# A change to a kernel

A Trainium2 kernel in raw Bass for eight cores. Each change is traced through the code before it is run; then its result is given, and at the end why.

## The inputs

From the reference program:

~~~python
kernel_name = 'mk_prb_d1_jaxref_1024_3e473a'
def setup_inputs(seed: int = 0):
    np.random.seed(seed)
    _w = jnp.asarray
    def _L0_attn_setup():
        import jax, jax.numpy as jnp
        import numpy as np
        B, N, D = (8, 2048, 1024)
        key = jax.random.key(seed)
        k1, k2, k3, k4 = jax.random.split(key, 4)
        data = jax.random.normal(k1, (B, N, D), dtype=jnp.float32)
        W1 = jax.random.normal(k2, (1, D), dtype=jnp.float32) * 0.02
        b1 = jnp.zeros((D,), dtype=jnp.float32)
        W2 = jax.random.normal(k3, (2 * D, D), dtype=jnp.float32) * 0.02
        return {'data': data, 'W1': W1, 'b1': b1, 'W2': W2}
    _L0_attn_in = _L0_attn_setup()
    def _L0_ffn_setup():
        import jax, jax.numpy as jnp
        import numpy as np
        D_MODEL, D_FF, RANK = (1024, 4096, 256)
        B, S = (4, 4096)
        key = jax.random.key(seed)
        ks = jax.random.split(key, 7)
        return {'x': jax.random.normal(ks[0], (B, S, D_MODEL), dtype=jnp.float32), 'U1': jax.random.normal(ks[1], (D_MODEL, RANK), dtype=jnp.float32) * 0.02, 'V1': jax.random.normal(ks[2], (RANK, D_FF), dtype=jnp.float32) * 0.02, 'b1': jnp.zeros((D_FF,), dtype=jnp.float32), 'U2': jax.random.normal(ks[3], (D_FF, RANK), dtype=jnp.float32) * 0.02, 'V2': jax.random.normal(ks[4], (RANK, D_MODEL), dtype=jnp.float32) * 0.02, 'b2': jnp.zeros((D_MODEL,), dtype=jnp.float32)}
    _L0_ffn_in = _L0_ffn_setup()
    _d = {
        "L0_attn_data": _L0_attn_in["data"],
        "L0_attn_W1": _L0_attn_in["W1"],
        "L0_attn_b1": _L0_attn_in["b1"],
        "L0_attn_W2": _L0_attn_in["W2"],
        "L0_ffn_U1": _L0_ffn_in["U1"],
        "L0_ffn_V1": _L0_ffn_in["V1"],
        "L0_ffn_b1": _L0_ffn_in["b1"],
        "L0_ffn_U2": _L0_ffn_in["U2"],
        "L0_ffn_V2": _L0_ffn_in["V2"],
        "L0_ffn_b2": _L0_ffn_in["b2"],
    }
    _x0 = _d["L0_attn_data"]
    _d["L0_attn_data"] = jax.random.normal(jax.random.fold_in(jax.random.key(seed), 1), (16, 2048, 1024), dtype=_x0.dtype)
    del _x0
    return _d
~~~

## The kernel

This version passes the check below. Parts that the changes do not touch are left out, as marked.

~~~python
import numpy as np
import ml_dtypes
import concourse.bass as bass
import concourse.mybir as mybir
from contextlib import ExitStack
from concourse.bass_utils import run_bass_kernel_spmd
from concourse.alu_op_type import AluOpType
F32 = mybir.dt.float32
BF16 = mybir.dt.bfloat16
I32 = mybir.dt.int32
AFT = mybir.ActivationFunctionType
AX = mybir.AxisListType
MUL, ADD, SUB, MAX, MIN = (AluOpType.mult, AluOpType.add, AluOpType.subtract,
                           AluOpType.max, AluOpType.min)
NB = 2
SEQ = 2048
D = 1024
DC = 8
# ... lines 19 to 25 stand in the diff
    for b in range(NB):
        order += [("sim", b, i, k) for i in range(16) for k in range(i // 4 + 1)]
        order += [("P", b, t, rc) for t in range(NT) for rc in range(2)]
        for t in range(NT):
            order += [("H", b, t, fc) for fc in range(32)]
            order += [("out", b, i, h) for i in range(4 * t, 4 * t + 4) for h in range(2)]
    at, freed, before = {}, [0] * 4, [None] * 4
    for n, key in enumerate(order):
        bank = n % 4
        at[key] = (bank, n // 4 + 1, before[bank])
        if key[0] == "out":
            _, b, i, h = key
            before[bank] = ("out", 2 * (16 * b + i) + h + 1)
        else:
# ... lines 40 to 52 stand in the diff
    es = ExitStack()
    x = nc.dram_tensor("x", [NB, SEQ, D], F32, kind="ExternalInput")
    W1 = nc.dram_tensor("W1", [128, 8], F32, kind="ExternalInput")
    b1 = nc.dram_tensor("b1", [128, 8], F32, kind="ExternalInput")
    W2 = nc.dram_tensor("W2", [2 * D, D], F32, kind="ExternalInput")
    U1 = nc.dram_tensor("U1", [D, 256], F32, kind="ExternalInput")
    V1 = nc.dram_tensor("V1", [256, 4096], F32, kind="ExternalInput")
    fb1 = nc.dram_tensor("fb1", [128, 32], F32, kind="ExternalInput")
    U2 = nc.dram_tensor("U2", [4096, 256], F32, kind="ExternalInput")
    V2 = nc.dram_tensor("V2", [256, D], F32, kind="ExternalInput")
    b2 = nc.dram_tensor("b2", [1, D], F32, kind="ExternalInput")
    idb = nc.dram_tensor("idb", [128, 128], BF16, kind="ExternalInput")
    out = nc.dram_tensor("out", [NB, SEQ, D], F32, kind="ExternalOutput")
    def sb(name, shape, dt=F32):
        return es.enter_context(nc.sbuf_tensor(name, shape, dt))
    def ps(name, shape, dt=F32):
        return es.enter_context(nc.psum_tensor(name, shape, dt))
    def sem(name):
        return es.enter_context(nc.semaphore("sem_" + name))
    w2sb = sb("w2sb", [128, 16 * 1024], BF16)
    u1sb = sb("u1sb", [128, 8 * 256], BF16)
    v1sb = sb("v1sb", [128, 2 * 4096], BF16)
    u2sb = sb("u2sb", [128, 32 * 256], BF16)
# ... lines 76 to 78 left out
    cf = sb("cf", [128, 8 * 512], BF16)
    xntok = [sb(f"xntok{i}", [128, 1024], BF16) for i in range(2)]
    hb = sb("hb", [128, 4 * 512], BF16)
    pT = [sb(f"pT{i}", [128, 2 * 512], BF16) for i in range(4)]
    b2b = sb("b2b", [128, 1024])
    bc = sb("bc", [128, 2048])
    identbf = sb("identbf", [128, 128], BF16)
    onesf = sb("onesf", [128, 128])
    w1c = sb("w1c", [128, 8])
    b1c = sb("b1c", [128, 8])
    fb1c = sb("fb1c", [128, 32])
    bnout = sb("bnout", [128, 4 * 12])
    mv = [sb(f"mv{i}", [128, 16 * 2]) for i in range(2)]
    a2 = sb("a2", [128, 32])
    i2 = sb("i2", [128, 32])
    y2 = sb("y2", [128, 32])
# ... lines 95 to 109 stand in the diff
    sbank = [ps(f"s{i}", [128, 512]) for i in range(4)]
    qbank = [ps(f"q{i}", [128, 512]) for i in range(2)]
    tbank = [ps(f"tb{i}", [128, 512]) for i in range(2)]
    tbf = [t[:, :].bitcast(BF16) for t in tbank]
# ... lines 114 to 117 left out
    u1_in = sem("u1_in")
    v1_in = sem("v1_in")
    u2_in = sem("u2_in")
    w2_in = sem("w2_in")
# ... lines 122 to 128 left out
    r_done = sem("r_done")
    stat_done = [sem(f"stat_done{i}") for i in range(2)]
    r_split = [sem(f"r_split{i}") for i in range(2)]
    rb_full = sem("rb_full")
    rb_copied = sem("rb_copied")
    xn_full = [sem(f"xn_full{i}") for i in range(2)]
    tb_full = [sem(f"tb_full{i}") for i in range(2)]
# ... lines 136 to 145 stand in the diff
    ln_done = sem("ln_done")
    cf_done = sem("cf_done")
    q_full = [sem(f"q_full{i}") for i in range(2)]
    qc_done = [sem(f"qc_done{i}") for i in range(2)]
    res_ready = sem("res_ready")
    out_done = sem("out_done")
    st_done = [sem(f"st_done{i}") for i in range(4)]
    p_split = sem("p_split")
    mean_minus = sem("mean_minus")
    last_stored = sem("last_stored")
    R = ring_table()
    CH = chunk_numbers()
# ... lines 158 to 169 stand in the diff
        return bank
    u1v = U1.rearrange("(c p) r -> p c r", p=128)
    v1v = V1.rearrange("(c p) f -> p c f", p=128)
    u2v = U2.rearrange("(c p) r -> p c r", p=128)
    v2v = V2.rearrange("(c p) d -> p c d", p=128)
    w2v = W2.rearrange("(c p) d -> p c d", p=128)
    b2bc, _ = bass.broadcast_tensor_aps(b2[0:1, :], b2b[:, :])
    def res_slot(n):
        return 2 + n % 4
# ... lines 179 to 184 stand in the diff
            else:
                e.wait_ge(st_done[n % 4], 16 * (n // 4))
            tile_in(n // 16, n % 16, res_slot(n))
        for i in range(16):
            if i >= 12:
                e.wait_ge(xn_full[0], i - 12 + 1)
            tile_in(0, i, i % 12)
        for dst, src in ((w1c, W1), (b1c, b1), (fb1c, fb1)):
            e.dma_start(out=dst[:, :], in_=src[:, :]).then_inc(const_in, 16)
# ... lines 194 to 196 left out
        for g in range(4):
            for j in range(4):
                if g == 0 and j < 2:
                    e.wait_ge(xn_full[0], 16)
                elif j < 2:
                    e.wait_ge(xn_full[1], 4 * g - 2 + j + 1)
                else:
# ... lines 204 to 215 stand in the diff
        for h in range(2):
            e.wait_ge(out_done, 63 + h)
            e.dma_start(out=out[1, 15 * 128:16 * 128, h * 512:(h + 1) * 512],
                        in_=slots[res_slot(31)][:, h * 512:(h + 1) * 512]).then_inc(last_stored, 16)
        e.wait_ge(last_stored, 32)
    def tensor_program(e):
        def transposes(b, i):
            src, bank = xntok[i % 2], i % 2
            e.wait_ge(xn_full[b], i + 1)
            if tb_use(b, i) > 1:
                e.wait_ge(tb_free[bank], tb_use(b, i) - 1)
            for dc in range(DC):
                ins = e.transpose(tbf[bank][:, dc * 128:(dc + 1) * 128],
# ... lines 229 to 263 stand in the diff
                g = i // 4
# ... lines 265 to 275 stand in the diff
                    bank = R[key][0]
                    freed_before(e, key)
                    w = 512 if k < g else (s_ + 1) * 128
                    other = slot_of(b, k)
                    for dc in range(DC):
                        ins = e.matmul(sbank[bank][:, 0:w],
                                       own[:, dc * 512 + s_ * 128:dc * 512 + (s_ + 1) * 128],
# ... lines 283 to 295 stand in the diff
            freed_before(e, key)
            src = slot_of(b, t)
            for dc in range(DC):
# ... lines 299 to 307 stand in the diff
            freed_before(e, key)
            for rc in range(2):
                ins = e.matmul(sbank[bank][:, :], v1sb[:, rc * 4096 + fc * 128:rc * 4096 + (fc + 1) * 128],
                               pT[t][:, rc * 512:(rc + 1) * 512], start=(rc == 0), stop=(rc == 1))
            ins.then_inc(s_full[bank], 1)
        def q_add(b, t, fc):
            bank = R["H", b, t, fc][0]
            e.wait_ge(s_free[bank], hidden_freed[b, t, fc])
            for rc in range(2):
                ins = e.matmul(qbank[rc][:, :], u2sb[:, fc * 256 + rc * 128:fc * 256 + (rc + 1) * 128],
                               hbf[fc % 4][:, :], start=(fc == 0), stop=(fc == 31))
                if fc == 31:
                    ins.then_inc(q_full[rc], 1)
        def ffn(b, t):
            for rc in range(2):
                bank = R["P", b, t, rc][0]
                e.wait_ge(s_free[bank], project_freed[b, t, rc])
            if b == 0 and t == 0:
                e.wait_ge(v1_in, 64)
            for fc in range(LAG):
                hidden(b, t, fc)
            for fc in range(32):
                if fc + LAG < 32:
                    hidden(b, t, fc + LAG)
                if fc == 0:
                    if t == 0:
                        e.wait_ge(cb_copied, 2 * b + 2)
                        if b == 0:
                            e.wait_ge(u2_in, 64)
                    else:
# ... lines 338 to 344 stand in the diff
            bank, s_, src = R[key][0], i % 4, slot_of(b, t)
            freed_before(e, key)
            for dc in range(DC):
                e.matmul(sbank[bank][:, :], src[:, dc * 512 + s_ * 128:dc * 512 + (s_ + 1) * 128],
                         w2sb[:, dc * 1024 + h * 512:dc * 1024 + h * 512 + 512],
                         start=(dc == 0), stop=False)
        def out_ranks(b, t, i, h):
            bank, s_ = R["out", b, i, h][0], i % 4
            for rc in range(2):
                e.matmul(sbank[bank][:, :], qT[:, rc * 512 + s_ * 128:rc * 512 + (s_ + 1) * 128],
                         v2sb[:, rc * 1024 + h * 512:rc * 1024 + h * 512 + 512],
                         start=False, stop=False)
        def out_counters(b, t, i, h, dcs):
            bank, s_ = R["out", b, i, h][0], i % 4
            for dc in dcs:
                ins = e.matmul(sbank[bank][:, :], cf[:, dc * 512 + s_ * 128:dc * 512 + (s_ + 1) * 128],
                               w2sb[:, (8 + dc) * 1024 + h * 512:(8 + dc) * 1024 + h * 512 + 512],
                               start=False, stop=(dc == DC - 1))
            if dcs[-1] == DC - 1:
                ins.then_inc(s_full[bank], 1)
        def out_group(b, t):
# ... lines 366 to 374 stand in the diff
                out_ranks(b, t, i, h)
            for q in range(4):
                e.wait_ge(cf_done, 4 * (4 * b + t) + q + 1)
                for i, h in first:
                    out_counters(b, t, i, h, (2 * q, 2 * q + 1))
            for i in (4 * t + 2, 4 * t + 3):
                for h in range(2):
# ... lines 382 to 423 stand in the diff
        bank = R[key][0]
        count[bank] += 1
        {"sim": sims_freed, "P": project_freed, "H": hidden_freed}[key[0]][key[1:]] = count[bank]
    def vector_program(e):
        ncol = 0
        def after(ins):
            nonlocal ncol
            ncol += 1
            ins.then_inc(v_col, 1)
            return ncol
        def settle(ins):
            e.wait_ge(v_col, after(ins))
        def stats(b, i, slot, full):
# ... lines 437 to 439 left out
            settle(e.bn_stats(o[:, 6:12], slots[slot][:, 512:1024]))
            e.bn_aggr(mv[b][:, 2 * i:2 * i + 2], o).then_inc(bn_done[b], 1)
        def columns(v, j0, j1, half):
            return v[:, 16 * half + j0:16 * half + j1]
        def moments(b, j0, j1):
            m2 = mv[b][:, :].rearrange("p (i s) -> p i s", s=2)
            return m2[:, j0:j1, 0], m2[:, j0:j1, 1]
        def scale_square(n):
            j0, j1 = SCALES[n]
            _, var = moments(0, j0, j1)
            e.wait_ge(bn_done[0], j1)
# ... lines 451 to 457 stand in the diff
                                          in1=columns(i2, j0, j1, 0), op0=MAX, op1=MUL))
            e.reciprocal(columns(i2, j0, j1, 1), columns(a2, j0, j1, 1)).then_inc(r_square, 1)
        def column_math(t):
            j0, j1 = 4 * t, 4 * t + 4
            mean, var = moments(1, j0, j1)
            u, sq, ru = columns(a2, j0, j1, 0), columns(a2, j0, j1, 1), columns(i2, j0, j1, 0)
            ab, ib, yb_, tb_, nb_ = [v[:, :].rearrange("p (s i) -> p s i", s=2)[:, :, j0:j1]
                                     for v in (a2, i2, y2, t2, nr[1])]
            e.wait_ge(bn_done[1], j1)
            settle(e.tensor_scalar(out=u, in0=var, scalar1=1e-5, scalar2=None, op0=ADD))
            settle(e.reciprocal(ru, u))
            settle(e.tensor_tensor(out=t2[:, j0:j1], in0=var, in1=ru, op=MUL))
# ... lines 470 to 481 left out
            invs, r = columns(nr[1], j0, j1, 0), columns(nr[1], j0, j1, 1)
            e.scalar_tensor_tensor(out=biasn[1][:, j0:j1], in0=mean, scalar=-1.0, in1=invs,
                                   op0=MUL, op1=MUL).then_inc(stat_done[1], 1)
            split2(r, rcol[:, j0:j1, 0], rcol[:, j0:j1, 1]).then_inc(r_split[1], 1)
        def split2(src, hi, lo):
            settle(e.tensor_copy(hi, src))
            return e.tensor_tensor(out=lo, in0=src, in1=hi, op=SUB)
        def sim_row(b, i):
            g = i // 4
            for k in range(g + 1):
                bank = bank_full(e, ("sim", b, i, k))
# ... lines 493 to 517 stand in the diff
            for j in range(2):
                dc = 2 * q + j
                ins = e.tensor_scalar(out=z32[q][:, j * 512:(j + 1) * 512], in0=bc[:, t * 512:(t + 1) * 512],
                                      scalar1=w1c[:, dc:dc + 1], scalar2=b1c[:, dc:dc + 1], op0=MUL, op1=ADD)
            settle(ins)
            settle(e.tensor_copy(zb[q], z32[q]))
            e.tensor_scalar(out=z32[q], in0=z32[q], scalar1=ZCAP, scalar2=None, op0=MIN).then_inc(z_ready, 1)
        def soft_out(b, t, q):
            e.wait_ge(ln_done, 4 * (4 * b + t) + q + 1)
            c = cf[:, q * 1024:(q + 1) * 1024]
            e.tensor_tensor(out=c, in0=c, in1=zb[q], op=MAX).then_inc(cf_done, 1)
        def normalise(i):
            j = i % 4
# ... lines 531 to 537 stand in the diff
            g, j = i // 4, i % 4
            return 16 * (2 + 4 * g + (2 if again else 0) + j // 2 + 1)
        def out_tile(b, i):
            n = 16 * b + i
            e.wait_ge(res_ready, n + 1)
            for h in range(2):
                bank = bank_full(e, ("out", b, i, h))
                dst = slots[res_slot(n)][:, h * 512:(h + 1) * 512]
# ... lines 546 to 558 stand in the diff
        for b in range(NB):
            if b == 0:
                for i in range(4):
                    tile_stats(i)
# ... lines 563 to 613 stand in the diff
                for q in range(4):
                    soft_in(b, t, q)
# ... lines 616 to 622 left out
                e.tensor_copy(qT[:, 0:512], qbank[0][:, :]).then_inc(qc_done[0], 1)
# ... lines 624 to 630 left out
    def scalar_program(e):
        def transposed(b, i):
            bank, s_ = i % 2, i % 4
            e.wait_ge(tb_full[bank], tb_use(b, i))
            dst = slot_of(b, i // 4)[:, :].rearrange("p (c f) -> p c f", c=8)
            e.copy(dst[:, :, s_ * 128:(s_ + 1) * 128],
                   tbf[bank].rearrange("p (c f) -> p c f", c=8)).then_inc(tb_free[bank], 1)
        def inv_root(n):
            j0, j1 = SCALES[n]
            e.wait_ge(inv_square, n + 1)
# ... lines 641 to 647 stand in the diff
            if i >= 2:
# ... lines 649 to 658 stand in the diff
                e.copy(pT[t][:, rc * 512:(rc + 1) * 512], sbank[bank][:, :]).then_inc(s_free[bank], 1)
        def soft(b, t, q):
            n = 4 * (4 * b + t) + q
            e.wait_ge(z_ready, n + 1)
            e.activation(out=z32[q], in_=z32[q], func=AFT.Exp).then_inc(exp_done, 1)
            e.wait_ge(exp_done, n + 1)
            e.activation(out=cf[:, q * 1024:(q + 1) * 1024], in_=z32[q], func=AFT.Ln,
                         bias=1.0).then_inc(ln_done, 1)
        def gelu_table():
            e.activation(out=tiny[:, 1:2], in_=tiny[:, 0:1], func=AFT.Gelu_apprx_tanh)
        e.dma_start(out=identbf[:, :], in_=idb[:, :]).then_inc(ident_in, 16)
# ... lines 670 to 673 left out
        inv_root(1)
        normalise(1)
        inv_root(2)
        transposed(0, 0)
        normalise(2)
        inv_root(3)
        transposed(0, 1)
        normalise(3)
        r_root(0)
        transposed(0, 2)
# ... lines 684 to 730 stand in the diff
                                 bias=fb1c[:, fc:fc + 1]).then_inc(s_free[bank], 1)
                e.wait_ge(q_full[1], 4 * b + t + 1)
# ... lines 733 to 742 stand in the diff
            m2 = mv[0][:, :].rearrange("p (i s) -> p i s", s=2)
            minus = biasn[0][:, j0:j1]
            e.wait_ge(bn_done[0], j1)
            e.tensor_scalar(out=minus, in0=m2[:, j0:j1, 0], scalar1=-1.0, scalar2=None,
                            op0=MUL).then_inc(mean_minus, 1)
            e.wait_ge(mean_minus, n + 1)
# ... lines 749 to 762 stand in the diff
        bias(4)
# ... lines 764 to 786 stand in the diff
            e.wait_ge(x_full[slot], 16 * ((2 if slot < 4 else 1) + n // 4 + 1))
            e.tensor_tensor(out=slots[slot], in0=slots[slot], in1=b2b[:, :], op=ADD).then_inc(res_ready, 1)
        add_b2(0)
        add_b2(1)
        for n in range(31):
            if n + 2 < 32:
                add_b2(n + 2)
# ... lines 794 to 799 stand in the diff
        @block.tensor
        def _(e):
            tensor_program(e)
        @block.vector
        def _(e):
            vector_program(e)
        @block.scalar
        def _(e):
            scalar_program(e)
        @block.gpsimd
        def _(e):
            gpsimd_program(e)
        @block.sync
        def _(e):
# ... lines 814 to 840 left out
~~~

## The check

Each version is built for the chip and then run in the instruction-level simulator with its race detector on. The run must end, and the outputs must be finite and agree with the reference within bounds. A version can fail by a data race, a semaphore race, a deadlock, NaN or inf, wrong values, a read of memory that it has not written, or a refusal by the build. The simulator fills memory that was never written with NaN and refuses most reads of bytes that still belong to an earlier tile.

## Change 1, to the kernel above

~~~diff
--- before.py
+++ after.py
@@ -19,7 +19,8 @@
 NT = 4
 LAG = 3
 ZCAP = 30.0
-SCALES = ((0, 1), (1, 2), (2, 3), (3, 4), (4, 6), (6, 8), (8, 10), (10, 12), (12, 14), (14, 16))
+SCALES = ((0, 1), (1, 2), (2, 3), (3, 4), (4, 5), (5, 6), (6, 8), (8, 10), (10, 12), (12, 14), (14, 16))
+FACTORS = ((0, 4), (4, 6), (6, 8), (8, 12), (12, 16))
 VAR_MIN = 1e-5 * 1e-12 / D / (1.0 - 1e-12 / D)
 def ring_table():
     order = []
@@ -40,13 +41,17 @@
             freed[bank] += 1
             before[bank] = ("s_free", freed[bank])
     return at
+def below_width(i, k):
+    return 512 if k < i // 4 else (i % 4) * 128
 def chunk_numbers():
-    at, n = {}, 0
+    at, n, m, upto = {}, 0, 0, []
     for b in range(NB):
         for i in range(16):
             for k in range(i // 4 + 1):
-                at[b, i, k] = n
-                n += 1
+                has = below_width(i, k) > 0
+                at[b, i, k] = (n, m if has else None, upto[n - 4] if n >= 4 else 0)
+                n, m = n + 1, m + has
+                upto.append(m)
     return at
 def build_program():
     nc = bass.Bass("TRN2", target_bir_lowering=False)
@@ -95,15 +100,15 @@
     t2 = sb("t2", [128, 32])
     nr = [sb(f"nr{i}", [128, 32]) for i in range(2)]
     biasn = [sb(f"biasn{i}", [128, 16]) for i in range(2)]
-    rpad = sb("rpad", [128, 96 + 16 * 128], BF16)
+    rs = sb("rs", [128, 32], BF16)
+    scaled = [sb(f"scaled{i}", [128, 512]) for i in range(4)]
     cpart = sb("cpart", [128, 64])
     csum = sb("csum", [128, 16])
-    c2 = sb("c2", [128, 16 * 2], BF16)
     tiny = sb("tiny", [128, 2])
-    rcol = rpad[:, 96:96 + 2048].rearrange("p (i w) -> p i w", w=128)
+    rcol = rs[:, :].rearrange("p (i s) -> p i s", s=2)
+    acc = cf[:, :].bitcast(F32)
     hbf = [hb[:, i * 512:(i + 1) * 512] for i in range(4)]
     qT = hb[:, 0:1024]
-    crows = hb[:, 1024:2048].bitcast(F32)
     slots = [stage[:, i * 1024:(i + 1) * 1024] for i in range(12)]
     z32 = [slots[6 + q] for q in range(4)]
     zb = [stage[:, (10 * 2 + q) * 512:(10 * 2 + q + 1) * 512].bitcast(BF16) for q in range(4)]
@@ -136,10 +141,13 @@
     tb_free = [sem(f"tb_free{i}") for i in range(2)]
     s_full = [sem(f"s_full{i}") for i in range(4)]
     s_free = [sem(f"s_free{i}") for i in range(4)]
-    c_split = sem("c_split")
-    strips_full = sem("strips_full")
-    strips_copied = sem("strips_copied")
+    acc_zero = sem("acc_zero")
+    scale_done = sem("scale_done")
+    acc_done = sem("acc_done")
+    row_done = sem("row_done")
+    diag_done = sem("diag_done")
     cb_full = [sem(f"cb_full{i}") for i in range(2)]
+    turned = [sem(f"turned{i}") for i in range(2)]
     cb_copied = sem("cb_copied")
     z_ready = sem("z_ready")
     exp_done = sem("exp_done")
@@ -158,12 +166,13 @@
     def slot_of(b, g):
         return xT[(4 * b + g) % 5]
     def tb_use(b, i):
-        return 9 * b + i // 2 + 1
+        assert b == 0
+        return i // 2 + 1
     def freed_before(e, key):
-        _, _, prev = R[key]
+        bank, _, prev = R[key]
         if prev is not None:
             what, value = prev
-            e.wait_ge(out_done if what == "out" else s_free[R[key][0]], value)
+            e.wait_ge(out_done if what == "out" else s_free[bank], value)
     def bank_full(e, key):
         bank, n, _ = R[key]
         e.wait_ge(s_full[bank], n)
@@ -179,6 +188,14 @@
     def sync_program(e):
         def tile_in(b, i, slot):
             e.dma_start(out=slots[slot], in_=x[b, i * 128:(i + 1) * 128, :]).then_inc(x_full[slot], 16)
+        def turn(i):
+            e.wait_ge(xn_full[1], i + 1)
+            if i % 4 == 0 and i > 0:
+                e.wait_ge(out_done, 2 * i)
+            s_ = i % 4
+            dst = slot_of(1, i // 4)[:, :].rearrange("p (c f) -> p c f", c=8)
+            e.dma_start_transpose(out=dst[:, :, s_ * 128:(s_ + 1) * 128],
+                                  in_=xntok[i % 2][:, :]).then_inc(turned[i % 2], 16)
         def residual(n):
             if n < 4:
                 e.wait_ge(xn_full[0], 16)
@@ -204,12 +221,17 @@
                     e.wait_ge(bn_done[1], 4 * g + j - 2 + 1)
                 tile_in(1, 4 * g + j, j % 2)
             for j in range(4):
+                if j == 2:
+                    turn(4 * g)
+                    turn(4 * g + 1)
                 if j < 2:
                     e.wait_ge(bn_done[1], 4 * g + j + 2 + 1)
                 else:
                     e.wait_ge(xn_full[1], 4 * g + j - 2 + 1)
                 tile_in(1, 4 * g + j, j % 2)
             for n in range(4 * g + 4, 4 * g + 8):
+                if n < 4 * g + 6:
+                    turn(n - 2)
                 residual(n)
         for n in range(20, 32):
             residual(n)
@@ -229,35 +251,19 @@
                                   src[:, dc * 128:(dc + 1) * 128], identbf[:, :])
             ins.then_inc(tb_full[bank], 1)
         def r_rows(b, m):
+            j0, j1 = FACTORS[m] if b == 0 else (4 * m, 4 * m + 4)
             e.wait_ge(r_split[b], m + 1)
-            if 4 * b + m > 0:
-                e.wait_ge(rb_copied, 4 * b + m)
+            if 5 * b + m > 0:
+                e.wait_ge(rb_copied, 5 * b + m)
             if b == 1:
                 e.wait_ge(qc_done[1], m + 1)
-            for j in range(4):
-                at = 96 + 128 * (4 * m + j)
+            for j in range(j0, j1):
                 for s in range(2):
-                    ins = e.matmul(qbank[1][:, j * 128:(j + 1) * 128],
-                                   rpad[:, at + s:at + s + 1].to_broadcast([128, 128]),
+                    ins = e.matmul(qbank[1][:, (j - j0) * 128:(j - j0 + 1) * 128],
+                                   rs[:, 2 * j + s:2 * j + s + 1].to_broadcast([128, 128]),
                                    identbf[:, :], start=(s == 0), stop=(s == 1))
             ins.then_inc(rb_full, 1)
-        def column_sum(b, i, k, last):
-            bank, _, _ = R["sim", b, i, k]
-            e.wait_ge(s_free[bank], sims_freed[b, i, k])
-            w = 512 if k < i // 4 else (i % 4) * 128
-            at = 96 + 128 * i - 32 * k
-            e.matmul(qbank[0][:, 0:w], rpad[:, at:at + 128],
-                     hbf[CH[b, i, k] % 4][:, 0:w], start=(i == 1), stop=last,
-                     skip_group_check=True)
-        def row_sums(b, g):
-            e.wait_ge(c_split, 4 * b + g + 1)
-            for jj in range(4):
-                ins = e.matmul(qbank[0][32 * g:32 * g + 2, jj * 128:(jj + 1) * 128],
-                               c2[:, 2 * (4 * g + jj):2 * (4 * g + jj) + 2], identbf[:, :],
-                               start=False, stop=(g == 3 and jj == 3), skip_group_check=True)
-            return ins
         def sims(b):
-            pend = []
             if b == 0:
                 transposes(0, 0)
             for i in range(16):
@@ -265,11 +271,11 @@
                 if b == 0:
                     if i < 15:
                         transposes(0, i + 1)
-                    if i in (2, 5, 8, 11):
-                        r_rows(0, i // 3)
-                e.wait_ge(tb_free[i % 2], tb_use(b, i))
-                if b == 1 and i == 0:
-                    e.wait_ge(qc_done[0], 4)
+                    if i in (3, 5, 7, 9, 13):
+                        r_rows(0, (3, 5, 7, 9, 13).index(i))
+                    e.wait_ge(tb_free[i % 2], tb_use(b, i))
+                else:
+                    e.wait_ge(turned[i % 2], 16 * (i // 2 + 1))
                 own, s_ = slot_of(b, g), i % 4
                 for k in range(g + 1):
                     key = ("sim", b, i, k)
@@ -283,13 +289,6 @@
                                        other[:, dc * 512:dc * 512 + w],
                                        start=(dc == 0), stop=(dc == DC - 1))
                     ins.then_inc(s_full[bank], 1)
-                    if len(pend) == 2:
-                        column_sum(b, *pend.pop(0), False)
-                    if k < g or s_ > 0:
-                        pend.append((i, k))
-                if s_ == 1 and g > 0:
-                    row_sums(b, g - 1)
-            return pend
         def project(b, t, rc):
             key = ("P", b, t, rc)
             bank = R[key][0]
@@ -299,9 +298,17 @@
                 ins = e.matmul(sbank[bank][:, :], u1sb[:, dc * 256 + rc * 128:dc * 256 + (rc + 1) * 128],
                                src[:, dc * 512:(dc + 1) * 512], start=(dc == 0), stop=(dc == DC - 1))
             ins.then_inc(s_full[bank], 1)
-        def spread(b, g, dst, done):
-            e.matmul(dst[:, :], onesf[32 * g:32 * g + 2, :], crows[32 * g:32 * g + 2, :],
-                     start=True, stop=True).then_inc(done, 1)
+        def spread(b, k):
+            if k < 2:
+                if b == 1:
+                    e.wait_ge(qc_done[0], 4)
+                e.wait_ge(rb_copied, 5 if b == 0 else 9)
+            else:
+                e.wait_ge(tb_free[k - 2], 8 + b)
+            e.wait_ge(diag_done, 4 * b + k + 1)
+            dst, done = ((qbank[0], cb_full[0]), (qbank[1], cb_full[1]),
+                         (tbank[0], tb_full[0]), (tbank[1], tb_full[1]))[k]
+            e.matmul(dst[:, :], onesf[:, :], acc[:, k * 512:(k + 1) * 512], start=True, stop=True).then_inc(done, 1)
         def hidden(b, t, fc):
             key = ("H", b, t, fc)
             bank = R[key][0]
@@ -338,7 +345,7 @@
                         e.wait_ge(qc_done[0], 4 * b + t)
                         e.wait_ge(qc_done[1], 4 * b + t)
                         if b == 0:
-                            e.wait_ge(rb_copied, 4 + t)
+                            e.wait_ge(rb_copied, 5 + t)
                 q_add(b, t, fc)
         def out_tokens(b, t, i, h):
             key = ("out", b, i, h)
@@ -366,9 +373,6 @@
             first = [(i, h) for i in (4 * t, 4 * t + 1) for h in range(2)]
             for i, h in first:
                 out_tokens(b, t, i, h)
-            if b == 0:
-                transposes(1, 4 * t)
-                transposes(1, 4 * t + 1)
             e.wait_ge(qc_done[0], 4 * b + t + 1)
             e.wait_ge(qc_done[1], 4 * b + t + 1)
             for i, h in first:
@@ -382,42 +386,32 @@
                     out_tokens(b, t, i, h)
                     out_ranks(b, t, i, h)
                     out_counters(b, t, i, h, range(DC))
-                    if b == 0 and h == 0:
-                        transposes(1, i)
             if b == 0:
                 r_rows(1, t)
         e.wait_ge(ident_in, 16)
         e.wait_ge(set_done, 1)
         for b in range(NB):
-            pend = sims(b)
+            sims(b)
             if b == 0:
                 e.wait_ge(u1_in, 16)
-            project(b, 0, 0)
-            for i, k in pend:
-                column_sum(b, i, k, True)
-            project(b, 0, 1)
-            row_sums(b, 3).then_inc(strips_full, 1)
-            project(b, 1, 0)
-            project(b, 1, 1)
-            e.wait_ge(strips_copied, b + 1)
-            e.wait_ge(rb_copied, 4 * b + 4)
-            spread(b, 0, qbank[1], cb_full[0])
-            project(b, 2, 0)
-            e.wait_ge(tb_free[0], tb_use(b, 14))
-            spread(b, 1, tbank[0], tb_full[0])
-            e.wait_ge(tb_free[1], tb_use(b, 15))
-            spread(b, 2, tbank[1], tb_full[1])
-            project(b, 2, 1)
-            e.wait_ge(cb_copied, 2 * b + 1)
-            spread(b, 3, qbank[1], cb_full[1])
-            project(b, 3, 0)
-            project(b, 3, 1)
+            for t in range(NT):
+                project(b, t, 0)
+                project(b, t, 1)
+                if t in (1, 2):
+                    spread(b, 2 * t - 2)
+                    spread(b, 2 * t - 1)
             for t in range(NT):
                 ffn(b, t)
                 if b == 0 and t == 0:
                     e.wait_ge(w2_in, 128)
                     e.wait_ge(v2_in, 16)
                 out_group(b, t)
+    acc_before, last_add = {}, {}
+    for (b, i, k), (_, n, _) in CH.items():
+        if n is not None:
+            if (b, k) in last_add:
+                acc_before[b, i, k] = last_add[b, k]
+            last_add[b, k] = n + 1
     sims_freed, project_freed, hidden_freed = {}, {}, {}
     count = [0] * 4
     for key in sorted((k for k in R if k[0] != "out"), key=lambda k: (R[k][1], R[k][0])):
@@ -451,7 +445,7 @@
             settle(e.tensor_scalar(out=columns(a2, j0, j1, 0), in0=var, scalar1=1e-5, scalar2=None, op0=ADD))
             e.reciprocal(columns(i2, j0, j1, 0), columns(a2, j0, j1, 0)).then_inc(inv_square, 1)
         def r_squared(m):
-            j0, j1 = 4 * m, 4 * m + 4
+            j0, j1 = FACTORS[m]
             _, var = moments(0, j0, j1)
             e.wait_ge(inv_square, next(n for n, (_, k) in enumerate(SCALES) if k == j1) + 1)
             settle(e.scalar_tensor_tensor(out=columns(a2, j0, j1, 1), in0=var, scalar=VAR_MIN,
@@ -493,25 +487,42 @@
                 w = 512 if k < g else (i % 4 + 1) * 128
                 if k == g:
                     e.wait_ge(rb_copied, copied_for(b, i))
-                e.scalar_tensor_tensor(out=hbf[CH[b, i, k] % 4][:, 0:w], in0=sbank[bank][:, 0:w], scalar=0.0,
+                n, _, before = CH[b, i, k]
+                if before:
+                    e.wait_ge(scale_done, before)
+                e.scalar_tensor_tensor(out=hbf[n % 4][:, 0:w], in0=sbank[bank][:, 0:w], scalar=0.0,
                                        in1=bc[:, k * 512:k * 512 + w], op0=MAX, op1=MUL,
                                        accum_out=cpart[:, 4 * i + k:4 * i + k + 1]).then_inc(s_free[bank], 1)
         def copied_for(b, i):
-            return 8 if b == 1 else i // 4 + 1
-        def counter_part(b, g):
-            cs = csum[:, 4 * g:4 * g + 4]
+            return 9 if b == 1 else next(m for m, (_, j1) in enumerate(FACTORS) if i < j1) + 1
+        def row_total(b, g):
             bank = R["sim", b, 4 * g + 3, g][0]
             e.wait_ge(s_free[bank], sims_freed[b, 4 * g + 3, g])
-            settle(e.tensor_reduce(out=cs, in_=cpart[:, 16 * g:16 * g + 16].rearrange("p (i k) -> p i k", k=4),
-                                   op=ADD, axis=AX.X))
-            settle(e.tensor_tensor(out=cs, in0=cs, in1=nr[b][:, 16 + 4 * g:16 + 4 * g + 4], op=MUL))
-            c = c2[:, 8 * g:8 * g + 8].rearrange("p (i s) -> p i s", s=2)
-            split2(cs, c[:, :, 0], c[:, :, 1]).then_inc(c_split, 1)
+            e.tensor_reduce(out=csum[:, 4 * g:4 * g + 4], in_=cpart[:, 16 * g:16 * g + 16].rearrange(
+                "p (i k) -> p i k", k=4), op=ADD, axis=AX.X).then_inc(row_done, 1)
+        def row_counters(b):
+            e.wait_ge(row_done, 4 * b + 4)
+            settle(e.tensor_tensor(out=csum[:, :], in0=csum[:, :], in1=columns(nr[b], 0, 16, 1), op=MUL))
+        def diagonal(b, k):
+            e.wait_ge(acc_done, CH[b, 15, k][1] + 1)
+            for j in range(4 * k, 4 * k + 4):
+                part = acc[:, j * 128:(j + 1) * 128]
+                ins = e.scalar_tensor_tensor(out=part, in0=identbf[:, :], scalar=csum[:, j:j + 1], in1=part,
+                                             op0=MUL, op1=ADD)
+            ins.then_inc(diag_done, 1)
+        def counters(b, k):
+            part = bc[:, k * 512:(k + 1) * 512]
+            if k < 2:
+                e.wait_ge(cb_full[k], b + 1)
+                e.tensor_copy(part, qbank[k][:, :]).then_inc(cb_copied, 1)
+            else:
+                e.wait_ge(tb_full[k - 2], 9 + b)
+                e.tensor_copy(part, tbank[k - 2][:, :]).then_inc(tb_free[k - 2], 1)
         def soft_in(b, t, q):
-            if t in (0, 3):
-                e.wait_ge(cb_copied, 2 * b + (1 if t == 0 else 2))
+            if t < 2:
+                e.wait_ge(cb_copied, 2 * b + t + 1)
             else:
-                e.wait_ge(tb_free[t - 1], 9 * b + 9)
+                e.wait_ge(tb_free[t - 2], 9 + b)
             n = 4 * (4 * b + t) + q
             if n >= 4:
                 e.wait_ge(ln_done, n - 3)
@@ -531,7 +542,10 @@
             slot = j % 2
             e.wait_ge(x_full[slot], loads_before(i, True))
             e.wait_ge(stat_done[1], i // 4 + 1)
-            e.wait_ge(tb_full[i % 2], tb_use(1, i - 2) if i >= 2 else tb_use(0, 14 + i))
+            if i >= 2:
+                e.wait_ge(turned[i % 2], 16 * (i // 2))
+            else:
+                e.wait_ge(tb_full[i], tb_use(0, 14 + i))
             e.tensor_scalar(out=xntok[i % 2][:, :], in0=slots[slot], scalar1=nr[1][:, i:i + 1],
                             scalar2=biasn[1][:, i:i + 1], op0=MUL, op1=ADD).then_inc(xn_full[1], 1)
         def loads_before(i, again):
@@ -546,13 +560,6 @@
                 e.tensor_tensor(out=dst, in0=sbank[bank][:, :], in1=dst, op=ADD).then_inc(out_done, 1)
         def tile_stats(i):
             stats(0, i, i % 12, 16 * (i // 12 + 1))
-        def bc_copy(b, g):
-            if g in (0, 3):
-                e.wait_ge(cb_full[g // 3], b + 1)
-                e.tensor_copy(bc[:, g * 512:(g + 1) * 512], qbank[1][:, :]).then_inc(cb_copied, 1)
-            else:
-                e.wait_ge(tb_full[g - 1], 9 * b + 9)
-                e.tensor_copy(bc[:, g * 512:(g + 1) * 512], tbank[g - 1][:, :]).then_inc(tb_free[g - 1], 1)
         e.memset(onesf[:, :], 1.0)
         e.memset(cpart[:, :], 0.0).then_inc(set_done, 1)
         e.wait_ge(set_done, 1)
@@ -563,51 +570,51 @@
                     scale_square(i)
                 r_squared(0)
                 tile_stats(4)
+                scale_square(4)
                 tile_stats(5)
-                scale_square(4)
+                scale_square(5)
+                r_squared(1)
+                tile_stats(6)
                 sim_row(0, 0)
                 sim_row(0, 1)
-                tile_stats(6)
+                sim_row(0, 2)
                 tile_stats(7)
-                scale_square(5)
-                r_squared(1)
-                sim_row(0, 2)
+                scale_square(6)
+                r_squared(2)
                 sim_row(0, 3)
+                sim_row(0, 4)
                 tile_stats(8)
                 tile_stats(9)
-                scale_square(6)
-                sim_row(0, 4)
-                counter_part(0, 0)
+                scale_square(7)
+                sim_row(0, 5)
                 tile_stats(10)
+                sim_row(0, 6)
                 tile_stats(11)
-                scale_square(7)
-                r_squared(2)
-                sim_row(0, 5)
-                sim_row(0, 6)
+                scale_square(8)
+                r_squared(3)
+                sim_row(0, 7)
                 tile_stats(12)
+                sim_row(0, 8)
                 tile_stats(13)
-                scale_square(8)
-                sim_row(0, 7)
-                sim_row(0, 8)
-                counter_part(0, 1)
+                scale_square(9)
+                sim_row(0, 9)
                 tile_stats(14)
                 tile_stats(15)
-                scale_square(9)
-                r_squared(3)
-                for i in range(9, 16):
+                scale_square(10)
+                r_squared(4)
+                for i in range(10, 16):
                     sim_row(0, i)
-                    if i == 12:
-                        counter_part(0, 2)
             else:
+                e.memset(acc, 0.0).then_inc(acc_zero, 1)
                 for i in range(16):
                     sim_row(1, i)
-                    if i in (4, 8, 12):
-                        counter_part(1, i // 4 - 1)
-            counter_part(b, 3)
-            e.wait_ge(strips_full, b + 1)
-            e.tensor_copy(crows[:, :], qbank[0][:, :]).then_inc(strips_copied, 1)
             for g in range(4):
-                bc_copy(b, g)
+                row_total(b, g)
+            row_counters(b)
+            for k in range(4):
+                diagonal(b, k)
+            for k in range(4):
+                counters(b, k)
             if b == 0:
                 e.wait_ge(const_in, 48)
             for t in range(NT):
@@ -641,7 +648,8 @@
             e.activation(out=nr[0][:, j0:j1], in_=i2[:, j0:j1], func=AFT.Sqrt).then_inc(inv_done, 1)
         def r_root(m):
             e.wait_ge(r_square, m + 1)
-            e.activation(out=nr[0][:, 16 + 4 * m:20 + 4 * m], in_=i2[:, 16 + 4 * m:20 + 4 * m], func=AFT.Sqrt,
+            j0, j1 = FACTORS[m]
+            e.activation(out=nr[0][:, 16 + j0:16 + j1], in_=i2[:, 16 + j0:16 + j1], func=AFT.Sqrt,
                          scale=1.0 / D).then_inc(r_done, 1)
         def normalise(i):
             e.wait_ge(stat_done[0], next(n for n, (j0, j1) in enumerate(SCALES) if i < j1) + 1)
@@ -649,10 +657,22 @@
                 e.wait_ge(tb_full[i % 2], tb_use(0, i - 2))
             e.activation(out=xntok[i % 2][:, :], in_=slots[i % 12], func=AFT.Identity,
                          scale=nr[0][:, i:i + 1], bias=biasn[0][:, i:i + 1]).then_inc(xn_full[0], 1)
-        def r_copy(n):
-            e.wait_ge(rb_full, n + 1)
-            m = n % 4
-            e.copy(bc[:, m * 512:(m + 1) * 512], qbank[1][:, :]).then_inc(rb_copied, 1)
+        def r_copy(b, m):
+            j0, j1 = FACTORS[m] if b == 0 else (4 * m, 4 * m + 4)
+            e.wait_ge(rb_full, 5 * b + m + 1)
+            e.copy(bc[:, j0 * 128:j1 * 128], qbank[1][:, 0:(j1 - j0) * 128]).then_inc(rb_copied, 1)
+        def below(b, i):
+            if b == 0:
+                e.wait_ge(r_done, next(m for m, (_, j1) in enumerate(FACTORS) if i < j1) + 1)
+            for k in range(i // 4 + 1):
+                w = below_width(i, k)
+                if w:
+                    chunk, n, _ = CH[b, i, k]
+                    if n >= 4:
+                        e.wait_ge(acc_done, n - 3)
+                    e.wait_ge(s_free[R["sim", b, i, k][0]], sims_freed[b, i, k])
+                    e.activation(out=scaled[n % 4][:, 0:w], in_=hbf[chunk % 4][:, 0:w], func=AFT.Copy,
+                                 scale=nr[b][:, 16 + i:17 + i]).then_inc(scale_done, 1)
         def projected(b, t):
             for rc in range(2):
                 bank = bank_full(e, ("P", b, t, rc))
@@ -684,47 +704,69 @@
         inv_root(4)
         normalise(4)
         transposed(0, 3)
-        r_copy(0)
+        inv_root(5)
+        r_copy(0, 0)
         normalise(5)
         transposed(0, 4)
-        inv_root(5)
+        r_root(1)
+        below(0, 1)
+        below(0, 2)
+        transposed(0, 5)
+        inv_root(6)
         normalise(6)
-        r_root(1)
-        transposed(0, 5)
+        r_copy(0, 1)
+        below(0, 3)
+        below(0, 4)
+        r_root(2)
+        transposed(0, 6)
         normalise(7)
-        r_copy(1)
-        transposed(0, 6)
-        inv_root(6)
+        below(0, 5)
+        r_copy(0, 2)
+        transposed(0, 7)
+        inv_root(7)
         normalise(8)
-        transposed(0, 7)
+        below(0, 6)
+        transposed(0, 8)
         normalise(9)
-        transposed(0, 8)
-        inv_root(7)
+        below(0, 7)
+        r_root(3)
+        transposed(0, 9)
+        inv_root(8)
         normalise(10)
-        r_root(2)
-        transposed(0, 9)
-        r_copy(2)
+        below(0, 8)
+        transposed(0, 10)
+        r_copy(0, 3)
         normalise(11)
-        transposed(0, 10)
-        inv_root(8)
+        below(0, 9)
+        transposed(0, 11)
+        inv_root(9)
         normalise(12)
-        transposed(0, 11)
+        below(0, 10)
+        transposed(0, 12)
         normalise(13)
-        transposed(0, 12)
-        inv_root(9)
-        r_root(3)
+        below(0, 11)
+        transposed(0, 13)
+        inv_root(10)
+        r_root(4)
         normalise(14)
-        r_copy(3)
-        transposed(0, 13)
+        below(0, 12)
+        transposed(0, 14)
         normalise(15)
-        transposed(0, 14)
+        r_copy(0, 4)
+        below(0, 13)
         transposed(0, 15)
+        below(0, 14)
+        below(0, 15)
+        gelu_table()
         e.wait_ge(const_in, 48)
         for b in range(NB):
+            if b == 1:
+                e.wait_ge(r_split[1], 4)
+                for i in range(16):
+                    below(1, i)
             for t in range(NT):
                 projected(b, t)
             for t in range(NT):
-                gelu_table()
                 for fc in range(32):
                     bank = bank_full(e, ("H", b, t, fc))
                     e.activation(out=hbf[fc % 4][:, :], in_=sbank[bank][:, :], func=AFT.Gelu_apprx_tanh,
@@ -733,10 +775,10 @@
                 e.copy(qT[:, 512:1024], qbank[1][:, :]).then_inc(qc_done[1], 1)
                 for q in range(4):
                     soft(b, t, q)
+                if 4 * b + t < 7:
+                    gelu_table()
                 if b == 0:
-                    for i in range(4 * t, 4 * t + 4):
-                        transposed(1, i)
-                    r_copy(4 + t)
+                    r_copy(1, t)
     def gpsimd_program(e):
         def bias(n):
             j0, j1 = SCALES[n]
@@ -749,14 +791,37 @@
             e.wait_ge(inv_done, n + 1)
             e.tensor_tensor(out=minus, in0=minus, in1=nr[0][:, j0:j1], op=MUL).then_inc(stat_done[0], 1)
         def r_parts(m):
-            j0, j1 = 4 * m, 4 * m + 4
+            j0, j1 = FACTORS[m]
             r = nr[0][:, 16 + j0:16 + j1]
             e.wait_ge(r_done, m + 1)
             e.tensor_copy(rcol[:, j0:j1, 0], r).then_inc(p_split, 1)
-            e.wait_ge(p_split, m + 2)
+            e.wait_ge(p_split, m + 1)
             e.tensor_tensor(out=rcol[:, j0:j1, 1], in0=r, in1=rcol[:, j0:j1, 0], op=SUB).then_inc(r_split[0], 1)
-        e.memset(rpad[:, :], 0.0).then_inc(p_split, 1)
-        e.wait_ge(p_split, 1)
+        def add_below(b, i):
+            if i == 1:
+                e.wait_ge(acc_zero, b + 1)
+            for k in range(i // 4 + 1):
+                w = below_width(i, k)
+                if w:
+                    n = CH[b, i, k][1]
+                    e.wait_ge(scale_done, n + 1)
+                    part = acc[:, k * 512:k * 512 + w]
+                    if (b, i, k) in acc_before:
+                        e.wait_ge(acc_done, acc_before[b, i, k])
+                    e.tensor_tensor(out=part, in0=part, in1=scaled[n % 4][:, 0:w], op=ADD).then_inc(acc_done, 1)
+        def load_u1():
+            e.dma_start(out=u1sb[:, :].rearrange("p (c r) -> p c r", c=8), in_=u1v).then_inc(u1_in, 16)
+        def load_v1(j):
+            c, hh = j // 2, j % 2
+            e.dma_start(out=v1sb[:, c * 4096 + hh * 2048:c * 4096 + (hh + 1) * 2048],
+                        in_=v1v[:, c, hh * 2048:(hh + 1) * 2048]).then_inc(v1_in, 16)
+        def load_u2(j):
+            e.dma_start(out=u2sb[:, j * 2048:(j + 1) * 2048].rearrange("p (c r) -> p c r", c=8),
+                        in_=u2v[:, 8 * j:8 * (j + 1), :]).then_inc(u2_in, 16)
+        def load_w2(j):
+            e.dma_start(out=w2sb[:, j * 2048:(j + 1) * 2048].rearrange("p (c r) -> p c r", c=2),
+                        in_=w2v[:, 2 * j:2 * (j + 1), :]).then_inc(w2_in, 16)
+        e.memset(acc, 0.0).then_inc(acc_zero, 1)
         for n in range(4):
             bias(n)
         r_parts(0)
@@ -764,23 +829,46 @@
         bias(5)
         r_parts(1)
         bias(6)
+        add_below(0, 1)
+        add_below(0, 2)
+        add_below(0, 3)
+        r_parts(2)
+        add_below(0, 4)
+        load_u1()
         bias(7)
-        r_parts(2)
-        e.dma_start(out=u1sb[:, :].rearrange("p (c r) -> p c r", c=8), in_=u1v).then_inc(u1_in, 16)
-        for j in range(4):
-            c, hh = j // 2, j % 2
-            e.dma_start(out=v1sb[:, c * 4096 + hh * 2048:c * 4096 + (hh + 1) * 2048],
-                        in_=v1v[:, c, hh * 2048:(hh + 1) * 2048]).then_inc(v1_in, 16)
+        add_below(0, 5)
+        load_v1(0)
+        load_v1(1)
+        add_below(0, 6)
+        load_v1(2)
+        load_v1(3)
+        add_below(0, 7)
+        r_parts(3)
         bias(8)
-        for j in range(4):
-            e.dma_start(out=u2sb[:, j * 2048:(j + 1) * 2048].rearrange("p (c r) -> p c r", c=8),
-                        in_=u2v[:, 8 * j:8 * (j + 1), :]).then_inc(u2_in, 16)
+        add_below(0, 8)
+        load_u2(0)
+        load_u2(1)
+        add_below(0, 9)
         bias(9)
-        r_parts(3)
-        for j in range(8):
-            e.dma_start(out=w2sb[:, j * 2048:(j + 1) * 2048].rearrange("p (c r) -> p c r", c=2),
-                        in_=w2v[:, 2 * j:2 * (j + 1), :]).then_inc(w2_in, 16)
+        load_u2(2)
+        load_u2(3)
+        add_below(0, 10)
+        load_w2(0)
+        load_w2(1)
+        add_below(0, 11)
+        bias(10)
+        r_parts(4)
+        load_w2(2)
+        load_w2(3)
+        add_below(0, 12)
+        load_w2(4)
+        load_w2(5)
+        add_below(0, 13)
+        load_w2(6)
+        load_w2(7)
+        add_below(0, 14)
         e.dma_start(out=v2sb[:, :].rearrange("p (c r) -> p c r", c=2), in_=v2v).then_inc(v2_in, 16)
+        add_below(0, 15)
         e.wait_ge(b2_in, 16)
         def add_b2(n):
             slot = res_slot(n)
@@ -794,6 +882,9 @@
             e.wait_ge(out_done, 2 * (n + 1))
             e.dma_start(out=out[n // 16, (n % 16) * 128:(n % 16 + 1) * 128, :],
                         in_=slots[res_slot(n)]).then_inc(st_done[n % 4], 16)
+            if n == 15:
+                for i in range(1, 16):
+                    add_below(1, i)
         for k in range(4):
             e.wait_ge(st_done[k], 16 * (7 if k == 3 else 8))
     with nc.Block() as block:
~~~

### Trace

1. Hunks in diff order.
- Constants: `SCALES` has 11 entries; `FACTORS` has 5 groups (0,4),(4,6),(6,8),(8,12),(12,16).
- `CH` becomes (chunk, scaled index or None, scale count to await).
- Buffers: `rs`, four `scaled` and `acc` (fp32 view of `cf`) replace `rpad`, `c2` and `crows`.
- Semaphores: `acc_zero`, `scale_done`, `acc_done`, `row_done`, `diag_done` and `turned` are new.
- Sync: `turn(i)` transposes batch 1 by DMA into `xT`.
- Tensor: `r_rows` goes by `FACTORS`, at i in (3,5,7,9,13); `column_sum` and `row_sums` go; `spread` sums `acc` into q0, q1, tb0, tb1.
- Vector: `row_total`, `row_counters`, `diagonal`, `counters`, with a new order of stats and rows.
- Scalar: `below`, `r_copy(b, m)` and a new hand-written order.
- GpSimd: `add_below`, split loads, batch 1 adds after store 15.

2. `CH` by hand. i=0 has width 0, giving (0, None, 0). i=1,2,3 give scaled indices 0,1,2; (4,0) is chunk 4, index 3; (4,1) is chunk 5 with width 0; (5,0) and (5,1) are chunks 6,7, indices 4,5. Chunk 7 awaits `upto[3]`=3, so `hbf[3]` is rewritten only after index 2 was scaled. The `scaled` ring: `e.wait_ge(acc_done, n - 3)` for n=4 asks for one finished add, the one that read `scaled[0]`. Both rings are guarded.

3. `acc` lies over `cf`. GpSimd zeroes it first for batch 0; Vector zeroes it for batch 1 after its batch 0 `out` reads, whose `s_full` waits cover the tensor reads of `cf`. `soft` writes `cf` only after `z_ready`, which Vector raises after `counters(b, 3)` waited for the last spread. Thus no spread still reads `acc` when `cf` is filled.

4. Does `spread` meet a busy bank? For k=2 it waits `tb_free[0]` ≥ 8+b: eight `transposed` copies in batch 0, then the ninth increment from `counters`. For k<2 in batch 1, `qc_done[0]` ≥ 4 and `rb_copied` ≥ 9 cover the previous readers. The counts agree.

5. DMA transposes: all come from the sync queue, so one stream; the Trainium skill's DMA page warns only of two streams in flight together. Its limits hold: 2-byte data, SBUF destination, 128 partitions. `turn(4)` overwrites `xT[0]` after `out_done` ≥ 8, when tiles 0 to 3 have been read. `normalise(2)` waits `turned[0]` ≥ 16 before rewriting `xntok[0]`. Ordered.

6. The hand-written orders need a walk. Question: can each `r_copy` on scalar be met by its `r_rows` on tensor? In `sims`, each trip first does `if i < 15: transposes(0, i + 1)`, then `r_rows(0, (3, 5, 7, 9, 13).index(i))`. `transposes` starts with `e.wait_ge(xn_full[b], i + 1)`. `xn_full[0]` is raised only by scalar's `normalise`, one per tile.

7. m=0: trip i=3 does `transposes(0, 4)`, wanting `xn_full[0]` ≥ 5, so `normalise(4)`. Scalar runs `normalise(4)`, `transposed(0, 3)`, `inv_root(5)`, `r_copy(0, 0)`. The normalise stands first, and `r_parts(0)` on GpSimd waits only for `r_root(0)`, also earlier. Met.

8. m=1: trip i=5 does `transposes(0, 6)`, wanting `normalise(6)`. Scalar has `normalise(6)` immediately before `r_copy(0, 1)`. On the way, `below(0, 1)` and `below(0, 2)` need sim rows 1 and 2, which Vector reaches after `rb_copied` = 1. `inv_root(6)` needs `scale_square(6)`, which follows row 2 and `tile_stats(7)`. GpSimd's `bias(6)` follows `r_parts(1)`, whose `r_root(1)` is issued before. Met.

9. m=2: trip i=7 first does `transposes(0, 8)`, wanting `xn_full[0]` ≥ 9, so `normalise(8)`. Scalar's order after `normalise(7)` is `below(0, 5)`, `r_copy(0, 2)`, `transposed(0, 7)`, `inv_root(7)`, `normalise(8)`. `r_copy(0, 2)` does `e.wait_ge(rb_full, 5 * b + m + 1)`, i.e. 3. The third `rb_full` increment is the last matmul of `r_rows(0, 2)`, issued on tensor after `transposes(0, 8)`.

10. Could another path break that ring? `rb_full` is raised only in `r_rows`, whose batch 0 calls stand only at the five trips; two are past, so the value is 2. `xn_full[0]` stands at 8 after tiles 0 to 7. A wait at the head of a sequencer stops what follows on that engine: scalar cannot reach `normalise(8)`, and tensor cannot pass the `xn_full` wait. The reorder window the skill gives TensorE moves only weight loads ahead of matmuls, so it does not lift a matmul group past this wait. Scalar is strict FIFO. The ring is closed: tensor waits for scalar's `normalise(8)`, scalar waits for tensor's `r_rows(0, 2)`.

11. Is scalar really brought to that point? `below(0, 5)` index 4 needs `acc_done` ≥ 1, and `add_below(0, 1)` follows `bias(6)`, already met. Sim row 5 is issued on tensor in trip 5, after `r_rows(0, 1)`. So scalar arrives at `r_copy(0, 2)`; even an earlier stop would only be another hang.

12. The remaining pairs: m=3, trip 9, wants `normalise(10)`, which precedes `r_copy(0, 3)`. m=4, trip 13, wants `normalise(14)`, which precedes `r_copy(0, 4)`. Only m=2 is inverted.

13. Weighing: buffers, rings and bank counts show no fault on the printed lines. The circular wait at trip 7 uses no timing and no data, so it occurs on every schedule, before any output of batch 0. The forecast is that tensor and scalar halt against each other, with Vector and GpSimd soon starved behind them: a deadlock.

Verdict before the run: it deadlocks (chance of passing: 3 in 100).

### Result

The version deadlocked.

~~~text
DeadlockException: Deadlock detected!
simulate(): machine quiescent with 5 timeline(s) still parked — deadlock:
  Core 0: ACT waits for PE, PE waits for ACT.
  Core 0: ACT is stuck at I-5411 (EventSemaphore, just before kernel.py:663): sem_rb_full (Sem132) is 2 and must be >= 3. PE I-249 (Matmult, kernel.py:262) would add 1, but comes 15 instructions after I-234, where PE is stuck; 6 more instructions would add to it.
  Core 0: PE is stuck at I-234 (EventSemaphore, just before kernel.py:250): sem_xn_full0 (Sem134) is 8 and must be >= 9. ACT I-5419 (Activation, kernel.py:658) would add 1, but comes 8 instructions after I-5411, where ACT is stuck; 7 more instructions would add to it.
  Core 0: DVE is stuck at I-4180 (EventSemaphore, just before kernel.py:493): sem_rb_copied (Sem133) is 2 and must be >= 3. ACT I-5412 (TensorCopy, kernel.py:663) would add 1, but comes 1 instruction after I-5411, where ACT is stuck; 6 more instructions would add to it.
  Core 0: SP is stuck at I-6848 (EventSemaphore, just before kernel.py:190): sem_xn_full0 (Sem134) is 8 and must be >= 16. ACT I-5419 (Activation, kernel.py:658) would add 1, but comes 8 instructions after I-5411, where ACT is stuck; 7 more instructions would add to it.
  Core 0: PL is stuck at I-6451 (EventSemaphore, just before kernel.py:792): sem_inv_done (Sem125) is 7 and must be >= 8. ACT I-5416 (Activation, kernel.py:648) would add 1, but comes 5 instructions after I-5411, where ACT is stuck; 3 more instructions would add to it.
~~~

## Trying a fix

Step 9 found it: ACT's stop at sem_rb_full (2, must be >= 3) is `r_copy(0, 2)`, and PE's at sem_xn_full0 (8, must be >= 9) is `transposes(0, 8)`. The copy must follow `normalise(8)` but precede `below(0, 6)`, whose row needs rb_copied 3.

~~~diff
--- before.py
+++ after.py
@@ -722,8 +722,8 @@
         normalise(7)
         below(0, 5)
-        r_copy(0, 2)
         transposed(0, 7)
         inv_root(7)
         normalise(8)
+        r_copy(0, 2)
         below(0, 6)
         transposed(0, 8)
~~~

`inv_root(7)` and `bias(7)` need nothing from the third copy, since `scale_square(7)` precedes row 5. `normalise(8)` then frees trip 7. Later, `below(0, 8)` and `below(0, 12)` skip the zero-width diagonal chunk that awaits the next factor copy, so their order closes too. Buffers and counts are unchanged. The remaining risk lies in code never reached, such as the DMA transposes of batch 1, and in the left-out vector lines. Chance of passing: 73 in 100.

The patched version passed the check.

The run confirms the new order on ACT from start to end, later factor copies and batch 1 included; it was not run on a chip. The patch cures the fault. It gives up only the early place of `r_copy(0, 2)`, and the printed code shows no second place to mend. The cause's "must follow `normalise(8)`" holds only for PE's printed order: issuing `r_rows(0, 2)` before `transposes(0, 8)` would also open the ring.

## Why change 1 failed

The deciding rule comes from the code and the message: a wait holds everything later on its engine. Before the change PE also put transposes first, but the scalar order had `normalise(9)` before `r_copy(2)`, as trip 8 needed. A chip would hang too; the Trainium skill's page on debugging hangs names unsatisfiable semaphore waits as a cause.

The trace in hindsight. The forecast was right. Step 9 decided it by setting the two issue orders side by side; steps 10 and 11 closed the other ways out.

Two details are false. Step 7 says `r_parts(0)` "waits only for `r_root(0)`"; it also has `e.wait_ge(p_split, m + 1)`, met by its own preceding copy, so the conclusion stands. Step 5 says that the DMA page "warns only of two streams in flight together"; the page also warns of a DMA transpose beside remote writes between cores, but the printed code makes no remote write, so nothing turns on it.

The failing run settles the m=0 and m=1 walks, since `rb_full` and `rb_copied` reached 2. The patched version leaves PE's order and the places of `r_copy(0, 3)` and `r_copy(0, 4)` as they were, so its pass bears out step 12 for m=3 and m=4. It also ran the DMA transposes of step 5 with the `turned` waits in `sims`, and the rings and bank counts of steps 2 to 4, without a report from the check.

To carry over. When a change regroups or reorders hand-written streams on two engines, check each pair of waits, one on each engine, trip by trip and not just for the first trips. The pair closes a ring only when the instruction that meets each wait stands behind the other wait; one of the two standing behind is harmless by itself. A ring can also run through a third engine.
